# A change to a kernel

A Trainium2 kernel in raw Bass. Each change is traced through the code before it is run; then its result is given, and at the end why.

## The inputs

The reference program's inputs, by name, type and shape:

~~~text
L0_attn_x: float32 [4, 512, 256]
L0_attn_Wqkv: float32 [256, 768]
L0_attn_bqkv: float32 [768]
L0_attn_Wout: float32 [256, 256]
L0_attn_bout: float32 [256]
L0_ffn_gate_w: float32 [8, 256]
L0_ffn_gate_b: float32 [8]
L0_ffn_w1: float32 [8, 512, 256]
L0_ffn_b1: float32 [8, 512]
L0_ffn_w2: float32 [8, 256, 256]
L0_ffn_b2: float32 [8, 256]
L1_attn_Wq: float32 [256, 256]
L1_attn_bq: float32 [256]
L1_attn_Wk: float32 [128, 256]
L1_attn_bk: float32 [128]
L1_attn_Wv: float32 [128, 256]
L1_attn_bv: float32 [128]
L1_attn_Wo: float32 [256, 256]
L1_attn_bo: float32 [256]
L1_attn_rand_matrix: float32 [8, 16]
L1_ffn_W1: float32 [1024, 256]
L1_ffn_W2: float32 [256, 1024]
L1_ffn_W3: float32 [1024, 256]
~~~

## The kernel

This version passes the check below. Parts that the changes do not touch are left out, as marked.

~~~python
from contextlib import ExitStack
import numpy as np
import concourse.bass as bass
from concourse import mybir
ALU = mybir.AluOpType
ACT = mybir.ActivationFunctionType
F32 = mybir.dt.float32
F32R = mybir.dt.float32r
F16 = mybir.dt.float16
U32 = mybir.dt.uint32
I32 = mybir.dt.int32
AX_X = mybir.AxisListType.X
P = 128
BATCH, SEQ, D = 4, 512, 256
TOKENS = BATCH * SEQ
TILES = TOKENS // P
BATCH_P = P // BATCH
BT = SEQ // P
KC = D // P
EPS = 1e-5
E, I = 8, 256
# ... lines 22 to 24 left out
H, HD = 16, 16
# ... lines 26 to 28 left out
SK = 64
NB = 2 * -(-((2 * TOKENS + E * (P - 1)) // P) // 2)
LIVE = (2 * TOKENS + E * (P - 1)) // P
PAIRS = -(-LIVE // 2)
# ... lines 33 to 38 stand in the diff
REC = REC_W1 + REC_W2 + 2 * IC
EARLY = E // 2 + 1
def f32(ap):
    return ap.bitcast(F32)
# ... lines 43 to 48 left out
class Semaphores:
# ... lines 50 to 53 left out
    def __call__(self, name):
        self.held.append(self.nc.alloc_semaphore(name=f"{self.tag}_{name}"))
# ... lines 56 to 61 left out
class Norm:
    def __init__(self, nc, sem, g, tag, slots, rows=None):
        self.nc, self.g, self.slots, self.rows = nc, g, slots, rows
        s = lambda n: sem(f"{tag}_{n}")
# ... lines 66 to 70 left out
        self.turned = s("turned")
        self.hi_done = s("hi_done")
        self.lo_done = s("lo_done")
# ... lines 74 to 113 left out
    def rstd(self, pool, b):
# ... lines 115 to 140 left out
    def normalise(self, dve, b, x_block):
        nc, g, q = self.nc, self.g, self.slot(b)
        dve.wait_ge(self.rstd_done, b + 1)
        if not isinstance(b, int) or b >= self.slots:
            dve.wait_ge(self.turned, b - self.slots + 1)
# ... lines 146 to 149 left out
    def turn(self, pe, b, banks, taken=None):
        nc, g, q = self.nc, self.g, self.slot(b)
        pe.wait_ge(self.xn_done, b + 1)
        if not isinstance(b, int) or b >= self.slots:
            pe.wait_ge(taken or self.lo_done, b - self.slots + 1)
        for k in range(KC):
            for i in range(BT):
                last = nc.tensor.transpose(g.ps[:, banks + k, i * P:(i + 1) * P],
                                           self.xn()[:, q, i, k * P:(k + 1) * P], g.ident[:, :])
        last.then_inc(self.turned, 1)
    def high(self, act, b, banks, xt_hi):
        act.wait_ge(self.turned, b + 1)
        self.nc.scalar.activation(xt_hi, self.g.ps[:, banks:banks + KC, :], ACT.Copy) \
            .then_inc(self.hi_done, 1)
    def low(self, dve, b, banks, xt_hi, xt_lo):
        dve.wait_ge(self.hi_done, b + 1)
        self.nc.vector.tensor_tensor(xt_lo, self.g.ps[:, banks:banks + KC, :], f32(xt_hi),
                                     ALU.subtract).then_inc(self.lo_done, 1)
class Choice:
    def __init__(self, nc, sem, g, norm, xt_of, banks):
        self.nc, self.g, self.norm, self.xt_of, self.banks = nc, g, norm, xt_of, banks
# ... lines 171 to 174 left out
    def out_of_turn(self, act, b, banks):
        self.norm.high(act, b, banks, self.xt_of(b))
    def logits_of(self, pe, b, bank):
        nc, g = self.nc, self.g
        pe.wait_ge(self.norm.hi_done, b + 1)
        if b >= self.banks:
            pe.wait_ge(self.logits_added, b - self.banks + 1)
# ... lines 182 to 188 stand in the diff
        mine = slice(b * BT, (b + 1) * BT)
        dve.wait_ge(self.logits_ready, b + 1)
        nc.vector.tensor_tensor(g.logits[:, mine, :],
                                g.ps[:, bank, 0:BT * E].rearrange("p (t e) -> p t e", e=E),
                                g.gate_b[:, :].unsqueeze(1).to_broadcast([P, BT, E]), ALU.add) \
            .then_inc(self.logits_added, 1)
        dve.wait_ge(self.logits_added, b + 1)
        for t in range(b * BT, (b + 1) * BT):
            last = nc.vector.max(g.top[:, t, :], g.logits[:, t, :])
        last.then_inc(self.top_done, 1)
        dve.wait_ge(self.top_done, b + 1)
        for t in range(b * BT, (b + 1) * BT):
            last = nc.vector.max_index(g.top_at[:, t, :], g.top[:, t, :], g.logits[:, t, :])
        last.then_inc(self.at_done, 1)
def program(nc, ins, out):
    with ExitStack() as ctx:
        sb = lambda n, shape, dt=F32: ctx.enter_context(nc.sbuf_tensor(n, shape, dt))
        sem = lambda n: ctx.enter_context(nc.semaphore(n))
        g = Shared()
        g.ps = ctx.enter_context(nc.psum_tensor("ps", [P, 8, 512], F32))
        g.x = sb("x", [P, TILES, D])
        g.turned_dram = [nc.dram_tensor(f"x_turned{n}", (TOKENS, D), F32, kind="Internal").ap() for n in range(2)]
        g.ident = sb("ident", [P, P])
# ... lines 212 to 216 left out
        g.rstd = sb("rstd", [P, BATCH, BT])
        g.ones = sb("ones", [P, P], F32R)
# ... lines 219 to 221 left out
        g.blocks = sb("blocks", [P, NB])
        g.token = sb("token", [P, 2 * TILES], F16)
        g.spare = sb("spare", [P, NB])
        g.stand_in = sb("stand_in", [P, NB])
# ... lines 226 to 232 stand in the diff
        g.top = sb("top", [P, TILES, 8])
        g.top_at = sb("top_at", [P, TILES, 8], U32)
        g.low_dram = nc.dram_tensor("low_weights", (E // 2, P, REC_W1 + REC_W2), F32, kind="Internal").ap()
        g.route_dram = nc.dram_tensor("route_rows", (2 * TILES, P), F32, kind="Internal").ap()
# ... lines 237 to 240 left out
        g.back = nc.alloc_sbuf_tensor_at("back", [P, BATCH, 2, BT, D], F32, offset=nc.sbuf_base + 2 * 3 * D * 4)
        g.back_here = [sem(f"back_here{b}") for b in range(BATCH)]
        g.back_half = sem("back_half")
        g.w_early = nc.alloc_sbuf_tensor_at("w_early", [P, E, REC_W1 + REC_W2], F32R,
                                            offset=nc.sbuf_base + E * (REC_W1 + REC_W2) * 4)
# ... lines 246 to 254 left out
        one = KC * HID * 4
# ... lines 256 to 279 left out
        f.norm = Norm(nc, sem, g, "fea_norm", 2)
# ... lines 281 to 295 left out
def spin(nc, g, bank, count):
    for _ in range(count):
        nc.tensor.matmul(g.ps[:, bank, 0:P], g.ident[:, :], g.column[:, :], start=True, stop=True)
def x_of(g):
    return lambda b: (lambda i: g.x[:, b * BT + i, :])
class Region:
    def __init__(self, nc, ctx, name, size):
        self.nc, self.name = nc, name
        self.base = self.at = nc.sbuf_base
        self.end = self.base + size
        ctx.enter_context(nc.sbuf_tensor(name, [P, size // 4], F32))
    def __call__(self, name, shape, dt=F32):
        tensor = self.nc.alloc_sbuf_tensor_at(f"{self.name}_{name}", shape, dt, offset=self.at)
        self.at += -(-(2 if dt == F16 else 4) * int(np.prod(shape[1:])) // 32) * 32
        assert self.at <= self.end, (self.name, name, self.at - self.end)
# ... lines 311 to 317 stand in the diff
    exact = dict(allow_small_or_imprecise_dtypes=True)
    nc.gpsimd.iota(g.column[:, :], [[1, P]], base=0, channel_multiplier=0, **exact)
    nc.gpsimd.iota(g.blocks[:, :], [[P, NB]], base=0, channel_multiplier=0, **exact)
    nc.gpsimd.iota(g.token[:, :], [[-TOKENS - 1, 2], [P, TILES]], base=1, channel_multiplier=1, **exact)
    nc.gpsimd.iota(g.spare[:, :], [[P, NB]], base=REAL + 1, channel_multiplier=1, **exact)
    nc.gpsimd.iota(g.row[:, :], [[0, 1]], base=0, channel_multiplier=1, **exact)
    nc.gpsimd.iota(g.stand_in[:, :], [[0, NB]], base=1, channel_multiplier=1, **exact)
    nc.gpsimd.iota(g.ahead[:, :], [[1, P]], base=0, channel_multiplier=-1, **exact).then_inc(done, 1)
    pool.wait_ge(done, 1)
    nc.gpsimd.tensor_scalar(g.strict[:, :], g.ahead[:, :], 0.0, None, ALU.is_gt)
    nc.gpsimd.tensor_scalar(g.minus_low[:, :], g.row[:, :], float(LO_ROW), -1.0, ALU.is_ge, ALU.mult).then_inc(done, 1)
    pool.wait_ge(done, 2)
    nc.gpsimd.tensor_scalar(g.row_e[:, :], g.minus_low[:, :], float(LO_ROW), None, ALU.mult).then_inc(done, 1)
    pool.wait_ge(done, 3)
    nc.gpsimd.tensor_tensor(g.row_e[:, :], g.row_e[:, :], g.row[:, :], ALU.add).then_inc(done, 1)
# ... lines 333 to 339 left out
        last = nc.vector.scalar_tensor_tensor(out=g.x[:, t, :], in0=f.back[:, b % 3, r, i, :],
                                              scalar=g.route[:, r, t:t + 1], in1=g.x[:, t, :],
                                              op0=ALU.mult, op1=ALU.add)
    last.then_inc(f.combined, 1)
def experts_stage(nc, g, ins, which, x_dram, f):
    with ExitStack() as ctx:
        tag = f"moe{which}"
        sb = lambda n, shape, dt=F32: ctx.enter_context(nc.sbuf_tensor(f"{tag}_{n}", shape, dt))
        sem = Semaphores(nc, ctx, tag)
# ... lines 349 to 351 left out
        if which == 0:
# ... lines 353 to 355 left out
            offset = sb("offset", [P, TILES, E])
# ... lines 357 to 361 left out
        top_atf = sb("top_atf", [P, TILES, 2])
# ... lines 363 to 366 left out
        pos = sb("pos", [P, 2, 2 * TILES])
# ... lines 368 to 382 left out
        if which == 0:
            by_gate = units("by_gate", [P, 2, SEQ])
# ... lines 385 to 408 left out
        pick = narrow("pick", [P, 2, TILES, E])
# ... lines 410 to 412 left out
        spot = narrow("spot", [P, 2, TILES, E])
# ... lines 414 to 422 left out
        if which == 0:
            consts, small_here, xn_stored, pool_const = sem("consts"), sem("small_here"), sem("xn_stored"), sem("pool_const")
# ... lines 425 to 442 left out
        routed, margin_done, route_done, chosen_done = (
            sem("routed"), sem("margin_done"), sem("route_done"), sem("chosen_done"))
# ... lines 445 to 448 left out
        scattered = [sem(f"scattered{s}") for s in range(2)]
        x_turned, xhi_done, xlo_done, h_ready = sem("x_turned"), sem("xhi_done"), sem("xlo_done"), sem("h_ready")
        sig_done, gate_done, y_done, y_turned = sem("sig_done"), sem("gate_done"), sem("y_done"), sem("y_turned")
# ... lines 452 to 461 stand in the diff
        if which == 0:
            jobs = split(g.wqkv, "wqkv") + split(g.wout, "wout")
        else:
            jobs = [(flat(had_r[:, :, :]), later[:, 0:2 * P], flat(ins["had"]))]
            for at in (slice(0, HC // 2), slice(HC // 2, HC)):
                jobs.append((flat(part[0][:, at, :]), flat(part[1][:, at, :]), flat(ins["w2"][:, at, :])))
# ... lines 468 to 472 left out
        h_part = lambda j, half: g.ps[:, 2 * (j % 2):2 * (j % 2) + size(j), :].rearrange(
            "p i (c h f) -> p i c h f", c=IC, h=2)[:, :, :, half, :]
# ... lines 475 to 482 left out
        def _(sp):
            if which == 0:
                for b in range(BATCH):
                    sp.dma_start(g.x[:, b * BT:(b + 1) * BT, :], x_dram[:, b * BT:(b + 1) * BT, :]) \
# ... lines 487 to 493 stand in the diff
            def stored_low(e):
                sp.dma_start(f32(w[1][:, e, :]), g.low_dram[e - E // 2]).then_inc(low_here[e - E // 2], 16)
            def biases():
# ... lines 497 to 501 left out
            if which == 0:
                sp.dma_start(g.gate_b[:, :], ins["gate_b"].rearrange("(a e) -> a e", a=1).partition_broadcast(P)) \
                    .then_inc(small_here, 16)
                sp.dma_start(g.iota[:, :], ins["iota"]).then_inc(small_here, 16)
# ... lines 506 to 526 left out
            for j, (hi, _, source) in enumerate(jobs):
# ... lines 528 to 536 left out
                if which == 1 and j == 1:
                    for b in range(BATCH):
                        mine = slice(b * BT, (b + 1) * BT)
                        sp.dma_start(g.x[:, mine, :], by_sixteens(g.turned_dram[0])[:, mine, :]).then_inc(x_here[b], 16)
# ... lines 541 to 546 left out
            if which == 0:
                for half, here in ((0, g.back_half), (1, g.back_here[0])):
                    tiles = slice(2 * half, 2 * half + 2)
# ... lines 550 to 552 left out
            for b in range(BATCH if which == 1 else 0):
                if b >= 3:
                    sp.wait_ge(f.combined, 2 * (b - 2))
                for r in range(2):
                    rows = g.made_dram[r * TOKENS:(r + 1) * TOKENS, :]
                    mine = by_sixteens(rows)[:, b * BT:(b + 1) * BT, :]
                    sp.dma_start(f.back[:, b % 3, r, :, :], mine).then_inc(f.back_here[b % 3], 16)
# ... lines 560 to 566 stand in the diff
            def offsets(b):
                if b == 0:
                    pool.wait_ge(sums_out, 1)
                    pool.wait_ge(small_here, 32)
                pool.wait_ge(shift_done, b + 1)
                mine = offset[:, b * BT:(b + 1) * BT, :]
                nc.gpsimd.tensor_tensor(mine, gate_sums[:, :].unsqueeze(1).to_broadcast([P, BT, E]),
                                        shift[:, b, :].unsqueeze(2).to_broadcast([P, BT, E]), ALU.mult) \
                    .then_inc(offset_done, 1)
                pool.wait_ge(offset_done, 2 * b + 1)
                nc.gpsimd.tensor_tensor(mine, mine, g.gate_b[:, :].unsqueeze(1).to_broadcast([P, BT, E]), ALU.add) \
                    .then_inc(offset_done, 1)
# ... lines 579 to 592 left out
            at = lambda q, n: bass.IndirectOffsetOnAxis(ap=index[:, q, n:n + 1], axis=0)
            def gather(j):
                if j >= AHEAD:
                    pool.wait_ge(x_turned, j - AHEAD + 1)
                for i in range(size(j)):
                    nc.gpsimd.indirect_dma_start(out=xs[:, j % AHEAD, i, :], out_offset=None, in_=g.xn_dram[:, :],
                                                 in_offset=at(0, 2 * j + i)).then_inc(gathered[j % AHEAD], 16)
# ... lines 600 to 612 left out
            if which == 1:
                f.first_norm.rstd(pool, 0)
        @block.tensor
        def _(pe):
            def turn_biases():
                pe.wait_ge(b1_filled, 1)
                for q in range(2 * IC):
                    last = nc.tensor.transpose(Y_BANK[:, q * P:(q + 1) * P], b1_src[:, q, :], g.ident[:, :])
                last.then_inc(b1_turned, 1)
            if which == 0:
                def turn_rows(b):
                    pe.wait_ge(x_here[b], 16)
                    if b >= 2:
                        pe.wait_ge(rows_copied, b - 1)
                    for k in range(KC):
                        for i in range(BT):
                            last = nc.tensor.transpose(g.ps[:, 4 + 2 * (b % 2) + k, i * P:(i + 1) * P],
                                                       g.x[:, b * BT + i, k * P:(k + 1) * P], g.ident[:, :])
                    last.then_inc(rows_turned, 1)
# ... lines 632 to 638 stand in the diff
                    pe.wait_ge(rows_copied, b + 1)
# ... lines 640 to 664 stand in the diff
                turn_rows(3)
                gates(2)
                turn_gates(1)
                gates(3)
# ... lines 669 to 673 left out
            nc.tensor.matmul(g.ps[:, 2, 0:TILES * E], g.ones[:, :], by_expert, start=True, stop=True)
            nc.tensor.matmul(g.ps[:, 3, 0:TILES * E], g.strict[:, :], by_expert, start=True, stop=True) \
                .then_inc(ranked, 1)
            spin(nc, g, 4, 13)
            pe.wait_ge(routed, 16)
            spin(nc, g, 4, 13)
# ... lines 680 to 688 left out
            if which == 1:
                pe.wait_ge(route_done, 2)
                nc.tensor.transpose(g.ps[0:2 * TILES, 7, 0:P], route[:, :, :].rearrange("p r t -> p (r t)"),
                                    g.ident[:, :]).then_inc(route_turned, 1)
# ... lines 693 to 722 left out
            def first(j, mine=None, between=None):
                mine = mine or [expert(2 * j + i) for i in range(size(j))]
# ... lines 725 to 749 left out
            def second(j, mine=None):
                mine = mine or [expert(2 * j + i) for i in range(size(j))]
# ... lines 752 to 805 left out
        def _(act):
            def high(e):
                act.wait_ge(rec_here[e], 16)
                raw = w[1 if e < E - LOADED else 0]
                nc.scalar.activation(w[0][:, e, :], f32(raw[:, e, :]), ACT.Copy).then_inc(hi_split, 1)
            def high_biases():
                act.wait_ge(b2_here, 32)
                nc.scalar.activation(b2_hi[:, :], b2_src[:, :], ACT.Copy).then_inc(b_hi, 1)
                act.wait_ge(b1_turned, 1)
                nc.scalar.activation(b1_hi[:, :], Y_BANK, ACT.Copy).then_inc(b_hi, 1)
            def tables():
                if which == 0:
                    act.wait_ge(pool_const, 1)
                nc.scalar.activation(blocks_of[:, :, :], g.blocks[:, :].unsqueeze(2).to_broadcast([P, NB, 2 * TILES]),
                                     ACT.Copy)
                nc.scalar.activation(rows_of[:, :, :], g.column[:, :].unsqueeze(2).to_broadcast([P, P, TILES]),
                                     ACT.Copy).then_inc(tables_done, 1)
# ... lines 823 to 828 left out
            def copy_rows(b):
                act.wait_ge(rows_turned, b + 1)
                nc.scalar.activation(xt_of(b), g.ps[:, 4 + 2 * (b % 2):6 + 2 * (b % 2), :], ACT.Copy) \
                    .then_inc(rows_copied, 1)
            def copy_gates(b):
# ... lines 834 to 840 stand in the diff
                act.wait_ge(sums_ps, 1)
                nc.scalar.activation(gate_sums[:, :], g.ps[:, 3, 0:E], ACT.Copy).then_inc(sums_out, 1)
                copy_rows(1)
                copy_gates(0)
                copy_rows(2)
                copy_gates(1)
                copy_rows(3)
                copy_gates(2)
# ... lines 849 to 858 stand in the diff
                    high(e)
            else:
                tables()
                routes()
                for e in range(E):
                    if e == E - 2:
                        high_biases()
                    high(e)
                act.wait_ge(route_turned, 1)
                nc.scalar.activation(route_rows[:, :], g.ps[0:2 * TILES, 7, 0:P], ACT.Copy, scale=0.5) \
                    .then_inc(rows_out, 1)
            def high_x(j):
# ... lines 871 to 873 left out
                nc.scalar.activation(xb[0][:, j % 2, 0:size(j), :, :], x_bank(j), ACT.Copy).then_inc(xhi_done, 1)
# ... lines 875 to 879 left out
            def high_y(j):
# ... lines 881 to 883 left out
                nc.scalar.activation(yb[0][:, j % 2, 0:size(j), :, :], y_bank(j), ACT.Copy).then_inc(yhi_done, 1)
            def out(j):
# ... lines 886 to 888 left out
                nc.scalar.activation(made[:, j % 2, 0:size(j), :], o_bank(j), ACT.Copy).then_inc(out_done, 1)
            def high_later(j):
                act.wait_ge(later_here, 16 * (j + 1))
                hi = jobs[j][0]
                nc.scalar.activation(hi, later[:, 0:hi.shape[1]], ACT.Copy).then_inc(later_hi, 1)
# ... lines 894 to 907 left out
            if which == 1:
# ... lines 909 to 911 left out
                nc.scalar.activation(g.w3[0][:, :, :], w3_raw[:, :, :], ACT.Copy).then_inc(w3_hi, 1)
                act.wait_ge(mixed, 1)
                nc.scalar.activation(flat(g.w2[0][:, :, :]), flat(g.ps[:, 4:8, :]), ACT.Copy, scale=HID ** -0.5) \
                    .then_inc(w2_hi, 1)
                f.first_norm.high(act, 0, 0, f.xt[0][:, 0, :, :])
        @block.vector
        def _(dve):
# ... lines 919 to 922 left out
            def low_weights(e):
                dve.wait_ge(hi_split, e + 1)
                nc.vector.tensor_tensor(w[1][:, e, :], f32(w[1][:, e, :]), f32(w[0][:, e, :]), ALU.subtract) \
                    .then_inc(lo_split, 1)
            def choose(b):
                choice.choose(dve, b, b)
            def logits(b):
                dve.wait_ge(gate_turned, b + 1)
                dve.wait_ge(offset_done, 2 * b + 2)
                for i in range(BT):
                    t = b * BT + i
# ... lines 934 to 973 stand in the diff
                                               in1=Y_BANK, op0=ALU.mult, op1=ALU.add).then_inc(b_row, 1)
                nc.vector.scalar_tensor_tensor(out=b2_row[:, :], in0=f32(b2_hi[:, :]), scalar=g.minus_low[:, :],
                                               in1=b2_src[:, :], op0=ALU.mult, op1=ALU.add).then_inc(b_row, 1)
            if which == 0:
                normalise_and_choose()
            if which == 1:
                nc.vector.tensor_tensor(margin[:, :], g.top[:, :, 1], g.top[:, :, 0], ALU.subtract).then_inc(margin_done, 1)
                nc.vector.tensor_copy(top_atf[:, :, :], g.top_at[:, :, 0:2]).then_inc(routed, 1)
                dve.wait_ge(routed, 1)
                for r in range(2):
                    last = nc.vector.tensor_tensor(pick[:, r, :, :], top_atf[:, :, r:r + 1].to_broadcast([P, TILES, E]),
                                                   g.iota[:, :].unsqueeze(1).to_broadcast([P, TILES, E]), ALU.is_equal)
                last.then_inc(routed, 1)
            dve.wait_ge(routed, 2)
            nc.vector.tensor_tensor(chosen[:, :, :], pick[:, 0, :, :], pick[:, 1, :, :], ALU.add) \
                .then_inc(chosen_done, 1)
            nc.vector.memset(count[:, 3, :], 1.0)
            if which == 0:
                nc.vector.tensor_tensor(margin[:, :], top_atf[:, :, 1], top_atf[:, :, 0], ALU.subtract) \
# ... lines 993 to 1019 left out
            for r in range(2):
                last = nc.vector.tensor_tensor(spot[:, r, :, :], pick[:, r, :, :],
# ... lines 1022 to 1024 left out
            nc.vector.tensor_reduce(pos[:, 0, :], spot[:, :, :, :].rearrange("p r t e -> p (r t) e"), AX_X, ALU.add) \
                .then_inc(routed, 1)
            dve.wait_ge(routed, 14)
            nc.vector.tensor_scalar(pos[:, 1, :], pos[:, 0, :], -(P - 1) / 2, ROUND_P, ALU.add, ALU.add) \
                .then_inc(routed, 1)
            dve.wait_ge(routed, 15)
            nc.vector.tensor_scalar(pos_block[:, :], pos[:, 1, :], ROUND_P, None, ALU.subtract).then_inc(routed, 1)
            dve.wait_ge(routed, 16)
            nc.vector.tensor_tensor(pos_row[:, :], pos[:, 0, :], pos_block[:, :], ALU.subtract)
            dve.wait_ge(tables_done, 1)
            nc.vector.tensor_tensor(slot_is[:, :, :], blocks_of[:, :, :],
                                    pos_block[:, :].unsqueeze(1).to_broadcast([P, NB, 2 * TILES]), ALU.is_equal) \
                .then_inc(routed, 1)
            dve.wait_ge(routed, 17)
            nc.vector.tensor_tensor(slot_token[:, :, :], slot_is[:, :, :],
                                    g.token[:, :].unsqueeze(1).to_broadcast([P, NB, 2 * TILES]), ALU.mult)
            for r in range(2):
                mine = slice(r * TILES, (r + 1) * TILES)
# ... lines 1043 to 1050 stand in the diff
            nc.vector.tensor_scalar(index_f[:, 6, :], slots, 0.0, float(REAL + 1), ALU.is_lt, ALU.mult)
            nc.vector.scalar_tensor_tensor(out=index_f[:, 1, :], in0=slots, scalar=0.0, in1=g.stand_in[:, :],
                                           op0=ALU.is_equal, op1=ALU.mult)
            nc.vector.scalar_tensor_tensor(out=index_f[:, 2, :], in0=slots, scalar=0.0, in1=g.spare[:, :],
                                           op0=ALU.is_equal, op1=ALU.mult).then_inc(routed, 1)
# ... lines 1056 to 1065 left out
            nc.vector.tensor_tensor(past[:, :, :], g.blocks[:, :].unsqueeze(2).to_broadcast([P, NB, E]),
                                    ends.unsqueeze(1).to_broadcast([P, NB, E]), ALU.is_ge).then_inc(routed, 1)
            dve.wait_ge(routed, 21)
            nc.vector.tensor_reduce(owner[:, :], past[:, :, :], AX_X, ALU.add).then_inc(routed, 1)
# ... lines 1070 to 1101 left out
            def low_later(j):
                dve.wait_ge(later_hi, j + 1)
                hi, lo, _ = jobs[j]
# ... lines 1105 to 1139 left out
def attention_stage(nc, g, ins):
    with ExitStack() as ctx:
        sb = lambda n, shape, dt=F32: ctx.enter_context(nc.sbuf_tensor(f"att_{n}", shape, dt))
        sem = Semaphores(nc, ctx, "att")
# ... lines 1144 to 1180 left out
        a_done, b_done, rot_done, hi_done, lo_done = (
            sem("a_done"), sem("b_done"), sem("rot_done"), sem("hi_done"), sem("lo_done"))
# ... lines 1183 to 1191 left out
        norm = Norm(nc, sem, g, "norm", BATCH)
        after = Norm(nc, sem, g, "after", 2)
# ... lines 1194 to 1199 left out
        SHIFTED = ((0,), (1,), (2, 3))
# ... lines 1201 to 1218 left out
        def _(sp):
# ... lines 1220 to 1234 left out
            def place_shift(w):
                sp.wait_ge(q_out, w + CARRY + 1)
                for a in range(2):
                    at = 64 * a + 3 * HD
# ... lines 1239 to 1264 left out
        def _(pool):
# ... lines 1266 to 1291 left out
            def low(n):
                pool.wait_ge(hi_done, n + 1)
# ... lines 1294 to 1298 left out
                last.then_inc(lo_done, 1)
# ... lines 1300 to 1341 left out
        def _(pe):
# ... lines 1343 to 1373 left out
            def turn_stack(w, stack, bank, done):
# ... lines 1375 to 1379 left out
                last.then_inc(done, 1)
            def turn_q(w):
                pe.wait_ge(lo_done, 4 * min(w // PAIR + 1, BATCH))
# ... lines 1383 to 1392 left out
            def scores(t):
# ... lines 1394 to 1397 left out
                for a in range(2):
                    if t:
                        pe.wait_ge(max_done, 2 * t + a - 1)
                    at, col = slice(64 * a, 64 * a + 3 * HD), 0
# ... lines 1402 to 1407 left out
            def shifted(t):
# ... lines 1409 to 1411 left out
                for a in range(2):
                    if t:
                        pe.wait_ge(exp_done, 2 * t + a - 1)
                    at, col = slice(64 * a, 64 * a + 3 * HD + 1), 0
# ... lines 1416 to 1494 left out
            for i in (2, 3):
                pe.wait_ge(lo_done, i)
# ... lines 1497 to 1499 left out
            for t in range(ALL + LAG + 5):
# ... lines 1501 to 1574 left out
                if 0 <= tail < BATCH - 1:
                    if u == 14:
                        if front < BATCH:
                            pe.wait_ge(v_out, 4 * front + 1)
                        else:
                            pe.wait_ge(after.hi_done, 2)
# ... lines 1581 to 1637 left out
        def _(act):
            def high_x(b, k, bank):
# ... lines 1640 to 1642 left out
                nc.scalar.activation(xt[0][:, k, :], g.ps[:, bank, :], ACT.Copy).then_inc(xhi_done, 1)
            def out_qk(b, i, bank):
# ... lines 1645 to 1649 left out
                nc.scalar.activation(qk[:, n % 2, :], g.ps[:, bank, :], ACT.Copy).then_inc(qk_out, 1)
            def out_v(b, i, bank):
# ... lines 1652 to 1654 left out
                nc.scalar.activation(v[:, b % 2, i, :, 0:HD], g.ps[:, bank, 0:D].rearrange("p (h d) -> p h d", d=HD),
                                     ACT.Copy).then_inc(v_out, 1)
            def high(b, i):
                n = 4 * b + i
                act.wait_ge(rot_done, n + 1)
                if b >= 2:
                    act.wait_ge(q_ps, PAIR * (b - 1))
                    act.wait_ge(k_ps, PAIR * (b - 1))
                halves = rot[:, n % 2, :].rearrange("p (s h d) -> p s h d", s=2, d=HD)
                cols = lambda stack: stack[b % 2][:, i, :, :].rearrange("p h (c d) -> p h c d", d=HD)
                twice = lambda s: halves[:, s, :, :].unsqueeze(2).to_broadcast([P, H, 2, HD])
                nc.scalar.activation(cols(q_stack)[:, :, 0:3:2, :], twice(0), ACT.Copy)
                nc.scalar.activation(cols(k_stack)[:, :, 0:2, :], twice(1), ACT.Copy).then_inc(hi_done, 1)
            def out_q(w):
# ... lines 1669 to 1671 left out
                nc.scalar.activation(qt[:, w % 4, :], g.ps[:, 4, :], ACT.Copy).then_inc(q_out, 1)
# ... lines 1673 to 1680 left out
            def exponentials(t):
                w, step = t // STEPS, t % STEPS
                n = sum(SEQ - j * P for j in SHIFTED[step])
                at = part(SHIFTED[step][0])
# ... lines 1685 to 1690 left out
            def out_sums(group):
# ... lines 1692 to 1694 left out
                nc.scalar.activation(summed[:, group % 4, :], g.ps[:, 7, :], ACT.Copy).then_inc(sum_out, 1)
            def high_context(b, k, bank):
# ... lines 1697 to 1699 left out
                nc.scalar.activation(ct[0][:, k, :], g.ps[:, bank, :], ACT.Copy).then_inc(chi_done, 1)
# ... lines 1701 to 1707 left out
            nc.scalar.activation(b_hi[:, :], b_src[:, :], ACT.Copy).then_inc(b_hi_done, 1)
# ... lines 1709 to 1776 left out
        def _(dve):
# ... lines 1778 to 1790 left out
            def rope_a(n):
                dve.wait_ge(qk_out, n + 1)
                if n >= 2:
                    dve.wait_ge(lo_done, n - 1)
# ... lines 1795 to 1832 left out
            def normalise_group(q, bank):
# ... lines 1834 to 1838 left out
                mine = inv_sum[:, q, :].rearrange("p (i c) -> p i c", i=BT)
                nc.vector.reciprocal(mine, sums[:, :, :, HD]).then_inc(inv_done, 1)
# ... lines 1841 to 1848 left out
            def add(b, half, bank):
                dve.wait_ge(x_biased, b + 1)
                dve.wait_ge(out_ps, 2 * b + half + 1)
                rows = g.x[:, b * BT + 2 * half:b * BT + 2 * half + 2, :].rearrange("p t d -> p (t d)")
                nc.vector.tensor_tensor(rows, rows, g.ps[:, bank, :], ALU.add).then_inc(x_added, 1)
            def may_overwrite(m):
                if m == 0:
                    dve.wait_ge(xt_ps, 2 * BATCH)
                elif m == 1:
                    dve.wait_ge(lo_done, BT * BATCH)
                else:
                    dve.wait_ge(xn_stored[m - 2], 16)
                    dve.wait_ge(after.turned, m - 1)
# ... lines 1862 to 1877 left out
            def add_back(b, half):
# ... lines 1879 to 1882 left out
                for r in range(2):
                    if r:
                        dve.wait_ge(combined, 4 * b + 2 * half + 1)
# ... lines 1886 to 2004 left out
            for half in range(2):
                add(LAST, half, 2 + half)
                dve.wait_ge(x_added, 2 * LAST + half + 1)
# ... lines 2008 to 2015 left out
def hadamard_stage(nc, g, ins, which, out, stored, f):
    with ExitStack() as ctx:
        tag = f"had{which}"
        sb = lambda n, shape, dt=F32: ctx.enter_context(nc.sbuf_tensor(f"{tag}_{n}", shape, dt))
        sem = Semaphores(nc, ctx, tag)
# ... lines 2021 to 2036 left out
        norm = f.first_norm if which == 0 else f.next_norm
# ... lines 2038 to 2041 left out
        bank = lambda n, half: 2 * (n % 2) + half
# ... lines 2043 to 2046 left out
        def _(sp):
# ... lines 2048 to 2075 left out
        def _(pool):
# ... lines 2077 to 2101 left out
        def _(pe):
# ... lines 2103 to 2106 left out
            def first(n):
# ... lines 2108 to 2110 left out
                if c == 0:
                    pe.wait_ge(norm.lo_done, b + 1)
# ... lines 2113 to 2119 left out
            def second(n):
# ... lines 2121 to 2124 left out
                for i in range(BT):
                    o = g.ps[:, pair(b) + i // 2, (i % 2) * D:(i % 2 + 1) * D]
                    at = slice(i * P, (i + 1) * P)
# ... lines 2128 to 2135 left out
            def turn_tables():
                pe.wait_ge(f.widened, 1)
                pe.wait_ge(f.norm.lo_done, 1)
# ... lines 2139 to 2157 left out
        def _(act):
# ... lines 2159 to 2163 left out
            def high(n):
                act.wait_ge(y_done, n + 1)
                if n >= 4:
                    act.wait_ge(second_done, n - 3)
                nc.scalar.activation(yhi[:, n % 4, :], y[:, n % 2, :], ACT.Copy).then_inc(yhi_done, 1)
            sigmoid(0)
            for n in range(UNITS):
# ... lines 2171 to 2174 left out
                if which == 0 and n == UNITS - HC:
                    act.wait_ge(raw_here, 32)
                    for raw, w in zip(raws, (g.lqkv, g.lout)):
                        nc.scalar.activation(w[0][:, :, :], raw[:, :, :], ACT.Copy).then_inc(raw_hi, 1)
# ... lines 2179 to 2194 left out
        def _(dve):
# ... lines 2196 to 2227 left out
            for n in range(UNITS):
# ... lines 2229 to 2246 left out
                if which == 0 and b + 1 == BATCH:
# ... lines 2248 to 2250 left out
                    elif c == 2:
                        dve.wait_ge(norm.turned, BATCH - 1)
# ... lines 2253 to 2256 left out
def features_stage(nc, g, ins, f):
# ... lines 2258 to 2267 left out
    with ExitStack() as ctx:
        sb = lambda n, shape, dt=F32: ctx.enter_context(nc.sbuf_tensor(f"fea_{n}", shape, dt))
        sem = Semaphores(nc, ctx, "fea")
# ... lines 2271 to 2285 left out
        sums = sb("sums", [P, 2, HKV, H])
# ... lines 2287 to 2299 left out
        norm, next_norm = f.norm, f.next_norm
# ... lines 2301 to 2313 left out
        def _(sp):
# ... lines 2315 to 2321 left out
        def _(pool):
# ... lines 2323 to 2352 left out
        def _(pe):
# ... lines 2354 to 2365 left out
            def project(gr, c):
                pe.wait_ge(norm.lo_done, gr + 1)
# ... lines 2368 to 2374 left out
            def tile(t):
                gr, i = t // BT, t % BT
                at = slice(i * P, (i + 1) * P)
# ... lines 2378 to 2412 left out
            for s in STEPS:
# ... lines 2414 to 2416 left out
                mine, piece = values_of(s)
# ... lines 2418 to 2460 left out
        def _(act):
            def high(gr):
                if gr >= 2:
                    act.wait_ge(tile_ps, BT * (gr - 1))
                norm.high(act, gr, 0, xt[0][:, gr % 2, :, :])
# ... lines 2466 to 2475 left out
            def tables(gr):
# ... lines 2477 to 2479 left out
                nc.scalar.activation(table[:, gr % 2, :, :], g.ps[:, 0:2, :], ACT.Copy).then_inc(tables_done, 1)
# ... lines 2481 to 2490 left out
            def values(gr):
# ... lines 2492 to 2494 left out
                mine = v[:, BT * (gr % 2):BT * (gr % 2) + BT, :, :]
# ... lines 2496 to 2510 left out
            for s in STEPS:
# ... lines 2512 to 2525 left out
                mine, piece = values_of(s)
# ... lines 2527 to 2540 left out
        def _(dve):
# ... lines 2542 to 2586 left out
            def weigh(t):
# ... lines 2588 to 2591 left out
                nc.vector.tensor_tensor(
                    wv_prod[:, t % 2, :, :, :],
                    sums[:, t % 2, :, :].unsqueeze(3).to_broadcast([P, HKV, H, HD]),
                    v[:, t % 8, :, :].unsqueeze(2).to_broadcast([P, HKV, H, HD]), ALU.mult).then_inc(prod_done, 1)
# ... lines 2596 to 2636 left out
            dve.wait_ge(norm.turned, GROUPS)
# ... lines 2638 to 2679 left out
    arrays, ins = {}, {}
    for name, a in laid.items():
        arrays[f"in_{name}"] = _np.ascontiguousarray(a)
        ins[name] = nc.dram_tensor(f"in_{name}", a.shape, _mybir.dt.from_np(a.dtype), kind="ExternalInput").ap()
# ... lines 2684 to 2687 left out
~~~

## The check

Each version is built for the chip and then run in the instruction-level simulator with its race detector on. The run must end, and the outputs must be finite and agree with the reference within bounds. A version can fail by a data race, a semaphore race, a deadlock, NaN or inf, wrong values, a read of memory that it has not written, or a refusal by the build. The simulator fills memory that was never written with NaN and refuses most reads of bytes that still belong to an earlier tile.

## Change 1, to the kernel above

~~~diff
--- before.py
+++ after.py
@@ -33,6 +33,7 @@
 ODD = 2 * PAIRS - LIVE
 REAL = 2 * TOKENS
 LO_ROW = 32
+GATE_P = 32
 ROUND_P = 1.5 * 2.0 ** 23 * P
 REC_W1 = KC * 2 * I
 REC_W2 = IC * D
@@ -182,7 +183,7 @@
         for i in range(BT):
             for k in range(KC):
                 last = nc.tensor.matmul(g.ps[:, bank, i * E:(i + 1) * E], self.xt_of(b)[:, k, i * P:(i + 1) * P],
-                                        g.gate_w[:, k, :], start=(k == 0), stop=(k == KC - 1))
+                                        g.gate_w[:, k, 0:E], start=(k == 0), stop=(k == KC - 1))
         last.then_inc(self.logits_ready, 1)
     def choose(self, dve, b, bank):
         nc, g = self.nc, self.g
@@ -226,7 +227,7 @@
         g.row = sb("row", [P, 1])
         g.row_e = sb("row_e", [P, 1])
         g.minus_low = sb("minus_low", [P, 1])
-        g.gate_w = sb("gate_w", [P, KC, E])
+        g.gate_w = sb("gate_w", [P, KC, GATE_P])
         g.gate_b = sb("gate_b", [P, E])
         g.iota = sb("iota", [P, E])
         g.logits = sb("logits", [P, TILES, E])
@@ -311,7 +312,8 @@
         return tensor
     def again(self):
         self.at = self.base
-def constants(nc, pool, g, done):
+def constants(nc, pool, g, done, gate_cleared):
+    nc.gpsimd.memset(g.gate_w[:, :, :], 0.0).then_inc(gate_cleared, 1)
     nc.gpsimd.memset(g.neg_half[:, :], -0.5)
     nc.gpsimd.memset(g.eps[:, :], EPS)
     nc.gpsimd.memset(f32(g.ones[:, :]), 1.0)
@@ -452,10 +454,10 @@
         yhi_done, ylo_done, o_ready, out_done = sem("yhi_done"), sem("ylo_done"), sem("o_ready"), sem("out_done")
         if which == 0:
             norm = Norm(nc, sem, g, "norm", BATCH)
-            gate_here, sums_ps, sums_out, offset_done = (
-                sem("gate_here"), sem("sums_ps"), sem("sums_out"), sem("offset_done"))
-            rows_turned, rows_copied, gate_ps, gate_out, gate_turned, chosen_by = (
-                sem("rows_turned"), sem("rows_copied"), sem("gate_ps"), sem("gate_out"), sem("gate_turned"), sem("chosen_by"))
+            gate_cleared, gate_here, sums_ps, sums_out, offset_done = (
+                sem("gate_cleared"), sem("gate_here"), sem("sums_ps"), sem("sums_out"), sem("offset_done"))
+            rows_turned, rows_copied, logits_done = norm.turned, norm.hi_done, norm.lo_done
+            gate_ps, gate_out, gate_turned, chosen_by = sem("gate_ps"), sem("gate_out"), sem("gate_turned"), sem("chosen_by")
             xt_of = lambda b: xt[b // 2][:, b % 2, :, :]
         split = lambda t, name: [(t[0][:, k, :], t[1][:, k, :], ins[name][:, k, :]) for k in range(KC)]
         flat = lambda ap: ap.rearrange("p a n -> p (a n)")
@@ -487,7 +489,8 @@
                         .then_inc(x_here[b], 16)
                     if b == 0:
                         sp.dma_start(g.ident[:, :], ins["ident"]).then_inc(consts, 16)
-                        sp.dma_start(g.gate_w[:, :, :], ins["gate_w"]).then_inc(gate_here, 16)
+                        sp.wait_ge(gate_cleared, 1)
+                        sp.dma_start(g.gate_w[:, :, 0:E], ins["gate_w"]).then_inc(gate_here, 16)
             def record(e):
                 to = f32(w[1 if e < E - LOADED else 0][:, e, :])
                 sp.dma_start(to, ins["moe"][e][:, 0:REC_W1 + REC_W2]).then_inc(rec_here[e], 16)
@@ -560,7 +563,7 @@
         @block.gpsimd
         def _(pool):
             if which == 0:
-                constants(nc, pool, g, pool_const)
+                constants(nc, pool, g, pool_const, gate_cleared)
             nc.gpsimd.memset(b1_src[:, :, :], 0.0)
             nc.gpsimd.memset(b2_src[:, :], 0.0).then_inc(zeroed, 1)
             pool.wait_ge(zeroed, 1)
@@ -632,7 +635,7 @@
                 def sum_gates():
                     pe.wait_ge(gate_here, 16)
                     for k in range(KC):
-                        last = nc.tensor.matmul(g.ps[:, 3, 0:E], f32(g.ones[:, :]), g.gate_w[:, k, :],
+                        last = nc.tensor.matmul(g.ps[:, 3, 0:E], f32(g.ones[:, :]), g.gate_w[:, k, 0:E],
                                                 start=(k == 0), stop=(k == KC - 1))
                     last.then_inc(sums_ps, 1)
                 def gates(b):
@@ -640,25 +643,27 @@
                     if b == 3:
                         pe.wait_ge(sums_out, 1)
                     for k in range(KC):
-                        last = nc.tensor.matmul(g.ps[0:E, b, :], g.gate_w[:, k, :], xt_of(b)[:, k, :],
-                                                start=(k == 0), stop=(k == KC - 1))
+                        last = nc.tensor.matmul(g.ps[k * GATE_P:(k + 1) * GATE_P, b, :], g.gate_w[:, k, :],
+                                                xt_of(b)[:, k, :], start=True, stop=True)
                     last.then_inc(gate_ps, 1)
                 def turn_gates(b):
                     pe.wait_ge(gate_out, b + 1)
                     for i in range(BT):
-                        last = nc.tensor.transpose(g.ps[:, b, i * E:(i + 1) * E], by_gate[0:E, b % 2, i * P:(i + 1) * P],
-                                                   g.ident[0:E, 0:E])
+                        for k in range(KC):
+                            mine = slice(k * GATE_P, k * GATE_P + E)
+                            last = nc.tensor.matmul(g.ps[:, b, i * E:(i + 1) * E], by_gate[mine, b % 2, i * P:(i + 1) * P],
+                                                    g.ident[mine, mine], is_transpose=True,
+                                                    start=(k == 0), stop=(k == KC - 1))
                     last.then_inc(gate_turned, 1)
                 pe.wait_ge(pool_const, 1)
-                for _ in range(11):
+                for _ in range(8):
                     nc.tensor.matmul(g.ps[:, 0, 0:P], g.column[:, :], g.column[:, :], start=True, stop=True)
                 pe.wait_ge(consts, 16)
                 turn_rows(0)
                 sum_gates()
-                spin(nc, g, 2, 3)
                 turn_rows(1)
+                spin(nc, g, 2, 2)
                 gates(0)
-                spin(nc, g, 2, 2)
                 turn_rows(2)
                 gates(1)
                 turn_gates(0)
@@ -834,7 +839,8 @@
                 act.wait_ge(gate_ps, b + 1)
                 if b >= 2:
                     act.wait_ge(gate_turned, b - 1)
-                nc.scalar.activation(by_gate[0:E, b % 2, :], g.ps[0:E, b, :], ACT.Copy).then_inc(gate_out, 1)
+                both = slice(0, KC * GATE_P)
+                nc.scalar.activation(by_gate[both, b % 2, :], g.ps[both, b, :], ACT.Copy).then_inc(gate_out, 1)
             if which == 0:
                 tables()
                 copy_rows(0)
@@ -849,10 +855,9 @@
                 copy_gates(3)
                 normalise(0)
                 normalise(1)
-                high(0)
                 normalise(2)
                 normalise(3)
-                for e in range(1, 4):
+                for e in range(4):
                     high(e)
                 high_biases()
                 for e in range(4, E):
@@ -934,40 +939,43 @@
                     last = nc.vector.scalar_tensor_tensor(out=g.logits[:, t, :], in0=g.ps[:, b, i * E:(i + 1) * E],
                                                           scalar=g.rstd[:, b, i:i + 1], in1=offset[:, t, :],
                                                           op0=ALU.mult, op1=ALU.add)
-                last.then_inc(chosen_by, 1)
-            def choose_best():
-                top, at = top_atf, pos[:, 0, 0:TILES]
-                equal, numbered = spot[:, 0, :, :], spot[:, 1, :, :]
-                done = BATCH
+                last.then_inc(logits_done, 1)
+            def choose_best(half):
+                mine = slice(half * TILES // 2, (half + 1) * TILES // 2)
+                some = [P, TILES // 2, E]
+                value, top, at = g.logits[:, mine, :], top_atf[:, mine, :], pos[:, 0, mine]
+                equal, numbered = spot[:, 0, mine, :], spot[:, 1, mine, :]
+                dve.wait_ge(logits_done, 2 * half + 2)
+                done = 10 * half
                 for r in range(2):
-                    dve.wait_ge(chosen_by, done)
-                    nc.vector.tensor_reduce(top[:, :, r], g.logits[:, :, :], AX_X, ALU.max).then_inc(chosen_by, 1)
+                    nc.vector.tensor_reduce(top[:, :, r], value, AX_X, ALU.max).then_inc(chosen_by, 1)
                     dve.wait_ge(chosen_by, done + 1)
-                    nc.vector.tensor_tensor(equal, g.logits[:, :, :], top[:, :, r:r + 1].to_broadcast([P, TILES, E]),
-                                            ALU.is_equal).then_inc(chosen_by, 1)
+                    nc.vector.tensor_tensor(equal, value, top[:, :, r:r + 1].to_broadcast(some), ALU.is_equal) \
+                        .then_inc(chosen_by, 1)
                     dve.wait_ge(chosen_by, done + 2)
                     nc.vector.scalar_tensor_tensor(out=numbered, in0=equal, scalar=-float(E),
-                                                   in1=g.iota[:, :].unsqueeze(1).to_broadcast([P, TILES, E]),
+                                                   in1=g.iota[:, :].unsqueeze(1).to_broadcast(some),
                                                    op0=ALU.mult, op1=ALU.add).then_inc(chosen_by, 1)
                     dve.wait_ge(chosen_by, done + 3)
                     nc.vector.tensor_reduce(at, numbered, AX_X, ALU.min).then_inc(chosen_by, 1)
                     dve.wait_ge(chosen_by, done + 4)
-                    last = nc.vector.tensor_tensor(pick[:, r, :, :], numbered,
-                                                   at.unsqueeze(2).to_broadcast([P, TILES, E]), ALU.is_equal)
+                    last = nc.vector.tensor_tensor(pick[:, r, mine, :], numbered, at.unsqueeze(2).to_broadcast(some),
+                                                   ALU.is_equal)
                     if r == 0:
                         last.then_inc(chosen_by, 1)
                         dve.wait_ge(chosen_by, done + 5)
-                        nc.vector.scalar_tensor_tensor(out=g.logits[:, :, :], in0=pick[:, 0, :, :], scalar=-1e30,
-                                                       in1=g.logits[:, :, :], op0=ALU.mult, op1=ALU.add) \
-                            .then_inc(chosen_by, 1)
+                        nc.vector.scalar_tensor_tensor(out=value, in0=pick[:, 0, mine, :], scalar=-1e30,
+                                                       in1=value, op0=ALU.mult, op1=ALU.add).then_inc(chosen_by, 1)
                         done += 6
-                last.then_inc(routed, 2)
+                        dve.wait_ge(chosen_by, done)
+                last.then_inc(routed, 1)
             def normalise_and_choose():
                 for b in range(BATCH):
                     stats(b)
-                for b in range(BATCH):
-                    logits(b)
-                choose_best()
+                for half in range(2):
+                    logits(2 * half)
+                    logits(2 * half + 1)
+                    choose_best(half)
             def bias_rows():
                 dve.wait_ge(b_hi, 2)
                 nc.vector.scalar_tensor_tensor(out=b1_row[:, :], in0=f32(b1_hi[:, :]), scalar=g.minus_low[:, :],
@@ -1043,8 +1051,9 @@
                 nc.vector.tensor_tensor(slot_row[:, r, :, :], rows_of[:, :, :],
                                         pos_row[:, mine].unsqueeze(1).to_broadcast([P, P, TILES]), ALU.is_equal) \
                     .then_inc(spread, 1)
-            GAP = 1
-            low_weights(0)
+            GAP = 2 if which == 0 else 1
+            for e in range(GAP):
+                low_weights(e)
             dve.wait_ge(tokens_ps, 1)
             slots = g.ps[:, 1, 0:NB]
             nc.vector.tensor_scalar(index_f[:, 0, :], slots, 0.0, float(TOKENS + 1), ALU.is_lt, ALU.mult)
~~~

### Trace

1. The diff, in order.
   - `GATE_P = 32` is new.
   - `logits_of` narrows its read to `g.gate_w[:, k, 0:E]`.
   - `g.gate_w` grows from `[P, KC, 8]` to `[P, KC, 32]`, from 64 to 256 bytes per partition.
   - `constants` takes `gate_cleared` and opens with a memset of `gate_w`.
   - For `which == 0`, `rows_turned`, `rows_copied` and `logits_done` become `norm.turned`, `norm.hi_done` and `norm.lo_done`, and `gate_cleared` is added.
   - SP waits for `gate_cleared`, then loads columns 0:E.
   - `sum_gates` reads 0:E. `gates` writes two groups of 32 partitions in bank b. `turn_gates` issues two `is_transpose` matmuls per tile. Spins are cut and moved.
   - `copy_gates` copies 64 partitions into `by_gate`.
   - ACT issues `high(0)` after all four normalises.
   - `choose_best` runs in two halves of eight tiles on `chosen_by`, and `routed` gets 1 per half.
   - `GAP` is 2 for `which == 0`, and `low_weights(0)` and `low_weights(1)` open that part.

2. Who writes all 32 columns of `gate_w` before PE reads them? Pool runs `memset(g.gate_w[:, :, :], 0.0).then_inc(gate_cleared, 1)`. SP runs `sp.wait_ge(gate_cleared, 1)` and then the DMA to 0:E, which adds 16 to `gate_here`. PE runs `pe.wait_ge(gate_here, 16)` in `sum_gates`, ahead of `gates(0)`. Columns 8 to 31 are therefore zero, and columns 0 to 7 are written by the DMA after the memset. The memset stands first in `constants`, and the pool block shown calls that first, so SP's wait is met without SP's help. The narrowed reads keep N = 8 in `sum_gates` and `logits_of`.

3. Are the new operands of `gates` legal? The stationary operand is `[128, 32]`, the moving operand is `xt_of(b)[:, k, :]` at `[128, 512]`, and the output is 32 partitions by 512 fp32, one 2 KiB bank. For k=0 the output starts at partition 0, for k=1 at 32. The Trainium skill (PSUM) says that `first_mm` clears bits only over the bank and the quadrants written, so k=1 with `start=True` leaves the k=0 half alone. Different column tiles may use one bank at once. `gate_ps` sits on the k=1 matmul, the last issued, and matmuls complete in program order.

4. Does ACT read only written rows? `both` is 0:64, and both quadrants are fully written because the padding columns give zeros. `by_gate` is `[P, 2, SEQ]`, so 64 partitions fit. Before slot b%2 is reused at b=2, ACT waits for `gate_turned` 1; at b=3, for 2. `turn_gates(b)` waits for `gate_out` b+1, which also ends ACT's read of bank b before PE overwrites it.

5. `turn_gates`, b=0, i=0. For k=0 the operands are `by_gate[0:8, 0, 0:128]` and `ident[0:8, 0:8]`; for k=1 they are rows 32:40 and `ident[32:40, 32:40]`, which is again an 8 by 8 identity. Each output is `[128, 8]` in bank 0, columns 0:8. For i=3 the columns are 24:32. The values wanted are the sum of the two.
   - Does k=1 add? k=0 has `start=True`. The skill's PSUM page says an fp32 transpose sets the bits on its outputs, and confines "never accumulates" to 1- and 2-byte elements. `by_gate` comes from `units` without a printed dtype and `ident` is F32. A `start=False` write at set bits adds.
   - Does the next i's `start=True` spoil the earlier sum? It clears bits over the bank, not data, and the earlier pair is already finished.

6. Do the two transposes collide? k=0 reads partitions 0:8 and k=1 reads 32:40, so they lie in different row groups and both write all four quadrants of bank b. The skill's PSUM page warns that two TensorE writes from different row tiles of one tiling mode into one bank and quadrant raise `PSUM_COLLISION` on the chip, at 4 or more fp32 columns; here there are 8. No semaphore stands between them. That is a real silicon hazard. The check, however, runs in the simulator, where both instructions sit on one in-order queue. Whether its detector models row tiles of one engine is not settled by the printed lines. This remains the main risk and does not close.

7. The PSUM banks around the moved spins. `spin(nc, g, 2, 2)` writes bank 2 after `turn_rows(1)`, before `gates(2)` uses it, all on PE. `ident` is covered by `consts` 16. `sum_gates` uses bank 3, and `gates(3)` waits for `sums_out`. The warm-up of 8 writes bank 0 before `gates(0)`. The removed spins carried no wait or increment.

8. Can an aliased semaphore be met by foreign increments? `norm` has `BATCH` slots, so for b=0..3 `Norm.normalise` never waits on `turned`. `Norm.turn`, `high` and `low` would increment the three names. No printed line of the `which == 0` path calls them: `copy_rows` increments `rows_copied`, `turn_rows` increments `rows_turned`, and `logits` increments `logits_done`. ACT's local `normalise` is left out. The visible counts are each 1 per b, and `pe.wait_ge(rows_copied, b + 1)` and `b - 1` still hold. Three names are removed as new allocations and one is not, so the semaphore total does not grow.

9. `choose_best` counts. Half 0 starts at 0. For r=0 the increments reach 1, 2, 3, 4, then pick 5, then the masked value 6, with `dve.wait_ge(chosen_by, done)` at 6. For r=1 they reach 7, 8, 9, 10, and the last pick goes to `routed`. Half 1 starts at `done = 10`, reaches 16 and then 20. Each wait names exactly the preceding increment. `dve.wait_ge(logits_done, 2 * half + 2)` is 2 and then 4, after `logits(0..1)` and `logits(2..3)`. Slices are 0:8 and 8:16, so half 1 touches no bytes of half 0. Within a half, `equal`, `numbered` and `at` are rewritten for r=1 only after their readers' increments, 3, 5 and 5.

10. Does splitting `routed` expose `chosen`? Half 0 makes it 1, half 1 makes it 2, and `dve.wait_ge(routed, 2)` precedes the read of both picks. Every increment is by DVE in its strict queue. The later printed values 14 to 17 keep their base of 2. The subtraction of the two `top_atf` columns follows waits up to 17, which cover half 1's r=1 reduce.

11. Can the new ACT order and `GAP` deadlock? DVE waits for `hi_split` 1 and 2 before `tokens_ps`. ACT reaches `high(0)` and `high(1)` after `normalise(0..3)`, `copy_gates(3)` and `rec_here`. The `stats` that feed the normalises come earlier on DVE. ACT's order of e stays 0..7, so `dve.wait_ge(hi_split, e + 1)` names the right weights. The loop that uses `GAP` further on is left out. No printed wait on that path needs DVE beyond `low_weights(1)`.

12. SBUF growth is 192 bytes per partition; the total cannot be formed from the printed lines, and the growth is small.

13. Weighing. The counts, the zeroed padding, the quadrant clearing and the half split all close. The riskiest access is the k=1 transpose into bank b: its values rest on the fp32 transpose setting the bits under `start=(k == 0)`, and on in-order PE writes. If it fails, a bank conflict between row tiles comes first, then a refusal or a wrong sum from an accumulating transpose. The forecast is a pass in the simulator, with that access as the open doubt.

Verdict before the run: it passes the check (chance of passing: 66 in 100).

### Result

The version failed with a data race.

~~~text
PsumBankConflict: PSUM bank conflict (core 0): PE WRITE(ps) and the earlier PE WRITE(ps) both use PSUM bank 0, partitions 0-31, and nothing orders them: the earlier instruction is PE instruction #41 and engine PE is only synchronized with PE instructions through #30. PSUM collision: two Tensor Engine matmuls from different row tiles (stationary operands at SBUF partitions 0 and 32, tiling mode 32x128) write the same PSUM bank quadrant (partitions 0-127 and 0-127) without ordering. The PE array runs different row tiles of one tiling mode concurrently; on trn2 this is NRT error 1004 (PSUM_COLLISION) at 4 or more fp32 columns per matmul and silently wrong sums at 1-2 columns.
Prior Instruction I-539 :  PE Matmult wait:S[moe0_gate_out]>=1 out=[dt.float32@ps_set:[[4096, 128], [1, 8]]] in=[dt.float32@ident_set:[[128, 8], [1, 8]], dt.float32@moe0_units_by_gate_55_set:[[1024, 8], [1, 128]]] start_tensor_calc=True stop_tensor_calc=False is_transpose=True tile_size=(32, 128) tile_position=(0, 0) 
Current Instruction I-540 :  PE Matmult out=[dt.float32@ps_set:[[4096, 128], [1, 8]]] in=[dt.float32@ident_set+4128:[[128, 8], [1, 8]], dt.float32@moe0_units_by_gate_55_set+32768:[[1024, 8], [1, 128]]] start_tensor_calc=False stop_tensor_calc=True is_transpose=True tile_size=(32, 128) tile_position=(32, 0) 
~~~

## Trying a fix

Step 6 found this. I-539 and I-540 are its k=0 and k=1 transposes for b=0, i=0: tile positions (0, 0) and (32, 0), both writing eight fp32 columns of bank 0 on every quadrant. Both products can come from one row tile, with their accumulation kept.

~~~diff
--- before.py
+++ after.py
@@ -651,8 +651,7 @@
                     for i in range(BT):
                         for k in range(KC):
-                            mine = slice(k * GATE_P, k * GATE_P + E)
-                            last = nc.tensor.matmul(g.ps[:, b, i * E:(i + 1) * E], by_gate[mine, b % 2, i * P:(i + 1) * P],
-                                                    g.ident[mine, mine], is_transpose=True,
-                                                    start=(k == 0), stop=(k == KC - 1))
+                            both, mine = slice(0, KC * GATE_P), slice(k * GATE_P, k * GATE_P + E)
+                            last = nc.tensor.matmul(g.ps[:, b, i * E:(i + 1) * E], by_gate[both, b % 2, i * P:(i + 1) * P],
+                                                    g.ident[both, mine], start=(k == 0), stop=(k == KC - 1))
                     last.then_inc(gate_turned, 1)
                 pe.wait_ge(pool_const, 1)
~~~

Both matmuls now contract partitions 0:64 from row position 0, so queue order suffices. Columns 0:8 and 32:40 of ident select the two partial rows, and start on k=0 alone lets k=1 add them. All 64 rows are written and finite, and ident holds exact ones and zeros. No space or semaphore count changes. The remaining risk is a second fault behind this one, in the aliased semaphores, the split choice or the GAP order. Chance of passing: 77 in 100.

The patched version passed the check.

The pass shows that the check accepts the two accumulating matmuls with no semaphore between them once both use row position 0; the patched version was not run on a chip. The patch cures the fault and adds no wait. It gives up `is_transpose=True`, so the run leaves open whether an accumulating fp32 transpose would have summed rightly. Each product now contracts 64 partitions, zero products included. A PE wait between passes over `k`, with `start` and `stop` adapted, is another possible repair, which was not tried.

## Why change 1 failed

The deciding rule is on the Trainium skill's PSUM page: different row tiles may not write one bank and quadrant at the same time, and software has to order them. Before the change every transpose of `turn_gates` read `by_gate[0:E, ...]` and `g.ident[0:E, 0:E]`, so all shared one row tile. The fault is real on a chip: the page reports error 1004 measured at 4 or more fp32 columns.

The trace in hindsight. Step 6 found the exact pair and then failed to use it. It saw that "No semaphore stands between them", set this against "both instructions sit on one in-order queue" and left the detector open. Steps 5 and 13 also leaned on in-order PE writes, although step 13 put the row-tile conflict first among the possible failures. The rule makes row tiles an exception to queue order, and the check includes a race detector, so the unordered pair should have set the forecast at a failure.

Step 8 miscounts semaphores. Only `rows_turned` and `rows_copied` stop being allocated, since `logits_done` had no allocation before, and `gate_cleared` is added. Two go and one comes, so its conclusion that the total does not grow still holds.

Step 10 does not say which semaphore its "waits up to 17" name. The wait that covers half 1's r=1 reduce is the one for `chosen_by` 17. The printed waits for `routed` 14 to 17 all come after the subtraction, which follows `dve.wait_ge(routed, 2)`.

Step 3 is right: the `gates` writes fall in different quadrants, and the patched version keeps them.

To carry over. When a change splits a PE accumulation or transpose over operands that start at different 32-partition row offsets, check whether the outputs share a PSUM bank and quadrant. If they do and both instructions run in one tiling mode, PE issue order does not order the writes: use one row tile, or put a semaphore wait or an explicit drain between them.
